# A change to a kernel

A Trainium2 kernel in raw Bass. Each change is traced through the code before it is run; then its result is given, and at the end why.

## The inputs

From the reference program:

~~~python
kernel_name = 'mk_xattn_ffn_d1_seqx_r2_a49de9'
~~~

The reference program's inputs, by name, type and shape:

~~~text
x: float32 [2, 2048, 512]
ctx_768: float32 [2, 77, 384]
L0_xattn_Wq: float32 [512, 512]
L0_xattn_Wk: float32 [384, 512]
L0_xattn_Wv: float32 [384, 512]
L0_xattn_Wo: float32 [512, 512]
L0_xattn_bo: float32 [512]
L0_ffn_gate_w: float32 [8, 512]
L0_ffn_w1: float32 [8, 512, 2048]
L0_ffn_w2: float32 [8, 2048, 512]
~~~

## The kernel

This version passes the check below. Parts that the changes do not touch are left out, as marked.

~~~python
import concourse.bass as bass
from concourse import mybir
from concourse.alu_op_type import AluOpType as ALU
from contextlib import ExitStack
import math
F32 = mybir.dt.float32
F32R = mybir.dt.float32r
BF16 = mybir.dt.bfloat16
U32 = mybir.dt.uint32
ACT = mybir.ActivationFunctionType
AX = mybir.AxisListType
P = 128
B, S, D = 2, 2048, 512
H, HD = 8, 64
J, CK = 77, 384
E, F = 8, 2048
CAP = 2 * S // E
KD, KC, KF = D // P, CK // P, F // P
# ... lines 19 to 22 left out
CH = [(c * P, min(P, HJ - c * P)) for c in range(-(-HJ // P))]
NCH = len(CH)
WC = NCH * P
TPB = 2
NT = S // P
NBLK = B * NT // TPB
COLS = B * E
CT = CAP // P
EPS = 1e-5
CAND = 3
ROUNDS = 15
# ... lines 34 to 36 left out
def xattn_expert_choice(nc, x, ctx, wq, wk, wv, wo, bo, gate_w, w1, w2, out):
# ... lines 38 to 43 left out
    with top:
# ... lines 45 to 113 left out
        ps = top.enter_context(nc.psum_tensor("ps", [P, 8, 512], F32))
# ... lines 115 to 130 left out
        G, GF = 4, KF // 4
# ... lines 132 to 135 left out
        BH = put("BH", 66560, [P, B, NCH, 2 * OC], F32R)
        BL = put("BL", 87360, [P, B, NCH, 2 * OC], F32R)
# ... lines 138 to 166 left out
        folds = [(kind, b, c) for kind, n in (("A", KD), ("B", NCH)) for b in range(B) for c in range(n)]
# ... lines 168 to 181 left out
        d_xn2 = [sem(f"d_xn2{i}") for i in range(2)]
        (v_st1, v_mv1, g_ve1, g_rs1, g_nb1, a_xn, p_xT, a_xTh, v_xTl, p_s, v_nmax, a_exp, v_rec, g_prob,
         p_tails, p_pT, a_tails, v_tails, a_pTh, v_pTl, p_o, v_x1, v_lg, g_nm2, a_sq2, g_var2, g_ve2, g_rs2, g_nb2, a_xn2, g_ring,
         g_sd, v_gmax, v_gsub, a_gexp, v_grec, v_gate) = (sem(n) for n in (
             "v_st1 v_mv1 g_ve1 g_rs1 g_nb1 a_xn p_xT a_xTh v_xTl p_s v_nmax a_exp v_rec g_prob "
             "p_tails p_pT a_tails v_tails a_pTh v_pTl p_o v_x1 v_lg g_nm2 a_sq2 g_var2 g_ve2 g_rs2 g_nb2 a_xn2 g_ring "
# ... lines 188 to 325 left out
        def act_fold(act, n):
            act.wait_ge(p_fold, n + 1)
            src, hi, _ = fold_bufs(n)
            nc.scalar.activation(hi, src, ACT.Copy).then_inc(e_hi, 1)
        def dve_fold(dve, n):
            dve.wait_ge(e_hi, n + 1)
            src, hi, lo = fold_bufs(n)
            nc.vector.tensor_tensor(lo, src, hi.bitcast(F32), ALU.subtract).then_inc(e_lo, 1)
        def act_setup(act):
# ... lines 335 to 337 left out
            for b in range(B):
                nc.scalar.activation(gate_cols(AH, b), gate_w_cols(), ACT.Copy).then_inc(e_gw, 1)
            for t in range(0, KD, 2):
                act.wait_ge(p_wqT, t + 1)
                nc.scalar.activation(wqT[:, t, :], ps[:, WQ_BANKS[t], :], ACT.Copy).then_inc(e_wqT[0], 1)
            for n in range(NA):
                act_fold(act, n)
                if n in (1, 3):
                    act.wait_ge(p_woT, n // 2 + 1)
                    nc.scalar.activation(woT[:, n - 1, :], ps[:, 6, :], ACT.Copy).then_inc(e_woT, 1)
        def dve_setup(dve):
# ... lines 349 to 357 left out
            nc.vector.tensor_scalar(gw_sb[:], gw_sb[:], gw_mean[:], None, ALU.subtract).then_inc(e_gcen, 1)
# ... lines 359 to 375 left out
            for m, (dst, step, bank) in enumerate(((kx, 0, 2), (vx, PAIR, 2))):
# ... lines 377 to 390 left out
                if m == 0:
                    dve_xTl(dve, 0)
                    dve.wait_ge(e_gw, B)
                    for b in range(B):
                        nc.vector.tensor_tensor(gate_cols(AL, b), gate_w_cols(), gate_cols(AH, b).bitcast(F32),
                                                ALU.subtract).then_inc(e_gwl, 1)
# ... lines 397 to 410 left out
        block_pTh = put("pTh", 108160, [P, TPB, NCH, P], F32R)
        block_pTl = put("pTl", 113280, [P, TPB, NCH, P], F32R)
        last_pTh = put("last_pTh", 151552, [P, TPB, NCH, P], F32R)
        last_pTl = put("last_pTl", 156672, [P, TPB, NCH, P], F32R)
# ... lines 415 to 421 left out
        LOOP = (4, NBLK // B)
        def steps(eng, body):
            for i in range(FIRST, LOOP[0]):
                body(i, i % 2, i // 2, lambda n: 0 <= n < NBLK)
            with eng.Fori(LOOP[0] // 2, LOOP[1] // 2, 1) as k:
                for u in range(2):
                    body(2 * k + u, u, k, lambda n: True)
            for i in range(LOOP[1], LAST + 1):
                body(i, i % 2, i // 2, lambda n: 0 <= n < NBLK)
        def transposed(i, has):
# ... lines 432 to 437 stand in the diff
            return ps[:, 2 * t:2 * t + 2, HALF:SC]
        def out_halves(t):
            return ps[:, 4 + 2 * t:6 + 2 * t, 0:D // 2]
        def gate_out_at(t):
            return ps[:, 4 + 2 * t:6 + 2 * t, D // 2:OC]
        def x_banks(n):
            return ps[:, 6:8, :] if isinstance(n, int) and n == 0 else ps[:, 0:2, :]
        (s_init, s_bits, s_cand, s_hit, s_cnt, s_tot, s_kept, s_thr, s_link, s_mask, s_before, s_placed,
         s_vals, h_hot, h_used, h_found, h_fsum, h_idx) = (sem(n) for n in (
             "s_init s_bits s_cand s_hit s_cnt s_tot s_kept s_thr s_link s_mask s_before s_placed "
             "s_vals h_hot h_used h_found h_fsum h_idx").split())
        SLOTS = 3
        GATED = NBLK // B + 1
        CHOICE = GATED + ROUNDS // SLOTS
        def at(i, n):
            return isinstance(i, int) and i == n
        def probs_at(i):
            return (last_pTh, last_pTl) if at(i, NBLK) else (block_pTh, block_pTl)
# ... lines 456 to 533 left out
        def dve_places(dve, b, m):
# ... lines 535 to 538 left out
            link(nc.vector.tensor_tensor(run2[:], run[:], sums.rearrange("p (c t) -> p c t", t=NT), ALU.subtract))
# ... lines 540 to 549 left out
        def dve_gate_parts(b):
            prob = probs[:, b]
            link(nc.vector.tensor_copy(gp[0][:], prob))
            link(nc.vector.tensor_tensor(rest1[:], prob, gp[0][:], ALU.subtract))
            link(nc.vector.tensor_copy(gp[1][:], rest1[:]))
            link(nc.vector.tensor_tensor(rest2[:], rest1[:], gp[1][:], ALU.subtract))
# ... lines 556 to 567 left out
        def dve_vals(b, e0, e1):
            n0, n1 = e0 * NT, e1 * NT
            shape = [P, n1 - n0, CT]
            def each(t):
                return t.unsqueeze(2).broadcast_to(shape)
            quarters = inq[:].rearrange("p c t q -> p (c t) q")[:, n0:n1, :]
            link(nc.vector.tensor_tensor(quarters, each(quarter[:].rearrange("p c t -> p (c t)")[:, n0:n1]),
                                         quarter_iota[:].unsqueeze(1).broadcast_to(shape), ALU.is_equal))
            numbers = [part_iota[:].broadcast_to([P, n1 - n0]), tile_iota[:, b].rearrange("p e t -> p (e t)")[:, n0:n1],
                       *(g[:].rearrange("p c t -> p (c t)")[:, n0:n1] for g in gp)]
            for v, number in enumerate(numbers):
                last = nc.vector.tensor_tensor(vals[:, b, e0:e1, :, v, :].rearrange("p c t q -> p (c t) q"),
                                               quarters, each(number), ALU.mult)
            last.then_inc(s_vals, 1)
# ... lines 582 to 598 left out
        def dve_found(dve, m, bank):
            c = LOOKUPS[m]
            dve.wait_ge(h_used, m + 1)
            nc.vector.tensor_copy(found[:].rearrange("p v q -> p (v q)"), choice(bank)[3]).then_inc(h_found, 1)
            dve.wait_ge(h_found, m + 1)
            nc.vector.tensor_tensor(fsum[:], found[:, 2, :], found[:, 3, :], ALU.add).then_inc(h_fsum, 1)
            nc.vector.scalar_tensor_tensor(out=flat_idx[:, bass.ds(c * CT, CT)], in0=found[:, 1, :], scalar=float(P),
                                           in1=found[:, 0, :], op0=ALU.mult, op1=ALU.add)
            dve.wait_ge(h_fsum, m + 1)
            nc.vector.tensor_tensor(flat_gate[:, bass.ds(c * CT, CT)], fsum[:], found[:, 4, :],
                                    ALU.add).then_inc(h_idx, 1)
        PLAIN = (0, 1, E, E + 1)
        NPE = len(PLAIN) // B
        LOOKUPS = PLAIN + tuple(b * E + e for e in range(NPE, E) for b in range(B))
        f_raw = [sem(f"f_raw{i}") for i in range(2)]
        (f_w1h, f_w2h, f_w1l, f_w2l, f_up, f_gelu, f_hh, f_h, f_down, f_out, f_tr, f_eTh, f_eTl, f_ya, f_yd, f_rows,
# ... lines 615 to 628 left out
        def sp_attention(sp):
            def step(i, u, has):
# ... lines 631 to 634 left out
                if has(i - 2):
# ... lines 636 to 639 left out
                    sp.dma_start(to2, XN2[:, u]).then_inc(d_xn2[u], 16)
# ... lines 641 to 674 left out
        def pool_mean2(pool, n):
# ... lines 676 to 679 left out
            pool.tensor_tensor(nm2[:], sum2[:], minus_over_d[:], ALU.mult).then_inc(g_nm2, 1)
        def pool_rstd2(pool, n):
# ... lines 682 to 690 left out
            pool.wait_ge(g_nm2, n + 1)
            pool.wait_ge(g_rs2, n + 1)
            pool.tensor_tensor(nb2[:], nm2[:], rs2[:], ALU.mult).then_inc(g_nb2, 1)
        def pool_gather(pool, i):
            c = PLAIN[i]
            pool.wait_ge(h_idx, i + 1)
            if i == 0:
                pool.wait_ge(a_xn, NBLK)
                for u in range(2):
                    pool.wait_ge(d_xn2[u], 16 * NBLK // B // 2)
# ... lines 701 to 707 left out
        def pool_attention(pool):
            def step(i, u, half, has):
                if at(i, NBLK):
# ... lines 711 to 726 left out
        def act_gate_exp(act, n):
            act.wait_ge(v_gsub, n + 1)
            act.wait_ge(g_rs2, n + 1)
            for t in range(TPB):
                last = nc.scalar.activation(gexp[:, t, :], gsub[:, t, :], ACT.Exp, scale=rs2[:, t:t + 1],
                                            accum_out=gsum[:, t:t + 1])
            last.then_inc(a_gexp, 1)
        def act_normalise(act, src, rs, nb, dst, ready, done, n, tiles=range(TPB)):
            act.wait_ge(ready, n + 1)
            for t in tiles:
                last = nc.scalar.activation(dst[:, t, :], src[:, t, :], ACT.Identity, bias=nb[:, t:t + 1],
                                            scale=rs[:, t:t + 1])
            if TPB - 1 in tiles:
                last.then_inc(done, 1)
        def act_squares(act, n, u):
            act.wait_ge(g_nm2, n + 1)
            for t in range(TPB):
                last = nc.scalar.activation(XN2[:, u, t, :], X1[:, u, t, :], ACT.Square, bias=nm2[:, t:t + 1],
                                            accum_out=ssq2[:, t:t + 1])
            last.then_inc(a_sq2, 1)
        def act_xTh(act, n):
            act.wait_ge(p_xT, n + 1)
            nc.scalar.activation(xTh[:], x_banks(n), ACT.Copy).then_inc(a_xTh, 1)
        def act_attention(act):
            def exp(i, t, u):
# ... lines 752 to 756 left out
                nc.scalar.activation(g1s[:, u, t, :].rearrange("p (h e) -> p h e", h=2), gate_scores_at(t), ACT.Copy,
                                     scale=ring[u][:, 2, t:t + 1])
                for h in range(H):
                    last = nc.scalar.activation(PR[:, t, h, :], tile_scores(t)[:, h // 4, h % 4, :], ACT.Exp,
                                                bias=nmax[:, t, h:h + 1], scale=-1.0,
                                                accum_out=ssum[:, t * H + h:t * H + h + 1])
                last.then_inc(a_exp, 1)
            def step(i, u, half, has):
                if has(i - 1):
                    pTh, _ = probs_at(i)
# ... lines 767 to 775 stand in the diff
                    act_squares(act, i - 2, u)
# ... lines 777 to 784 stand in the diff
                    act_gate_exp(act, i - 2)
                if has(i):
                    exp(i, 1, u)
                if has(i - 2):
                    act_normalise(act, X1[:, u], rs2, nb2, XN2[:, u], g_nb2, a_xn2, i - 2, (0,))
                if transposed(i, has):
                    act_xTh(act, i + 1)
                if has(i - 2):
                    act_normalise(act, X1[:, u], rs2, nb2, XN2[:, u], g_nb2, a_xn2, i - 2, (1,))
                if at(i, 0):
                    for n in range(NA, len(folds)):
                        act_fold(act, n)
# ... lines 797 to 805 stand in the diff
            last.then_inc(done, 1)
        def aggregate(st, mv, done):
            for t in range(TPB):
                last = nc.vector.bn_aggr(mv[:, t, :], st[:, t, :])
            last.then_inc(done, 1)
        def dve_gate_scores(dve, n):
            dve.wait_ge(v_lg, (n + 1) * TPB)
            nc.vector.tensor_reduce(gmax[:], glog[:], AX.X, ALU.max).then_inc(v_gmax, 1)
            dve.wait_ge(v_gmax, n + 1)
            nc.vector.tensor_tensor(gsub[:], glog[:], gmax[:].unsqueeze(2).broadcast_to([P, TPB, E]),
                                    ALU.subtract).then_inc(v_gsub, 1)
        def dve_gate(dve, n):
            dve.wait_ge(a_gexp, n + 1)
            nc.vector.reciprocal(grec[:], gsum[:]).then_inc(v_grec, 1)
            dve.wait_ge(v_grec, n + 1)
            b, pair = n // (NBLK // B), n % (NBLK // B) if isinstance(n, int) else n & (NBLK // B - 1)
            flat = probs[:].rearrange("p b e t -> p (b e t)")
            for t in range(TPB):
                to = b * (E * NT) + pair * TPB + t
                last = nc.vector.tensor_scalar(flat[:, bass.ds(to, E, step=NT)], gexp[:, t, :],
                                               grec[:, t:t + 1], None, ALU.mult)
            last.then_inc(v_gate, 1)
        def dve_x1(dve, n, t, u, loaded, stored):
            dve.wait_ge(p_o, n * TPB + t + 1)
            if t == 0:
# ... lines 831 to 836 stand in the diff
            if t == 0 and at(n, NBLK - 1):
                dve.wait_ge(v_gsub, n)
            nc.vector.tensor_tensor(glog[:, t].rearrange("p (h e) -> p h e", h=2), gate_out_at(t),
                                    g1s[:, u, t].rearrange("p (h e) -> p h e", h=2), ALU.add).then_inc(v_lg, 1)
        def dve_xTl(dve, n):
            dve.wait_ge(a_xTh, n + 1)
            nc.vector.tensor_tensor(xTl[:], x_banks(n), xTh[:].bitcast(F32), ALU.subtract).then_inc(v_xTl, 1)
        def dve_attention(dve):
            def reciprocal(i, t):
                dve.wait_ge(a_exp, 2 * i + t + 1)
                nc.vector.reciprocal(srec[:, t * H:(t + 1) * H],
                                     ssum[:, t * H:(t + 1) * H]).then_inc(v_rec, 1)
# ... lines 849 to 852 left out
            def step(i, u, half, has):
                if has(i - 2) and not at(i, NBLK):
                    dve_x1(dve, i - 2, 1, u, None, None)
                if at(i, NBLK):
                    dve_vals(0, 1, E // 2)
                pTh, pTl = probs_at(i)
                if has(i - 1):
                    dve.wait_ge(a_tails, i)
                    nc.vector.tensor_tensor(pTl[0:TAIL, :, NCH - 1, :], tails,
                                            pTh[0:TAIL, :, NCH - 1, :].bitcast(F32),
                                            ALU.subtract).then_inc(v_tails, 1)
                if round_at(i, 0) is not None:
                    dve_round(dve, 0, round_at(i, 0))
# ... lines 866 to 875 stand in the diff
                    dve_x1(dve, i - 2, 1, u, None, None)
                    for n in range(2):
                        dve_weights(dve, n)
                if has(i + 2):
                    dve.wait_ge(d_x[u], 16 * half + 32)
                    if has(i + 1):
                        dve.wait_ge(g_sd, i + 2)
                    nc.vector.bn_stats(st1[:, 0, :], XB[:, u, 0, :])
                if has(i):
                    maximum(i, 0)
                if at(i, 0):
# ... lines 887 to 894 left out
                if at(i, CHOICE + 1):
                    dve_vals(0, 0, 1)
                if has(i):
                    maximum(i, 1)
                if has(i + 2):
                    nc.vector.bn_stats(st1[:, 1, :], XB[:, u, 1, :]).then_inc(v_st1, 1)
                    dve.wait_ge(v_st1, i + 3)
                if has(i):
                    reciprocal(i, 0)
                if has(i + 2):
# ... lines 905 to 919 stand in the diff
                           16 * half - 16 + 16 * u if not isinstance(i, int) or i >= 3 else None)
                if transposed(i, has):
                    dve_xTl(dve, i + 1)
                if at(i, 0):
                    for n in range(NA, len(folds)):
                        dve_fold(dve, n)
                if at(i, GATED + 1):
                    dve_gate_parts(0)
                if at(i, CHOICE):
                    dve_chosen(dve, 0)
                if at(i, NBLK):
                    for k in range(KD):
                        dve_token_chunk(dve, 0, k, k)
                    dve_gate(dve, i - 2)
# ... lines 934 to 940 stand in the diff
                    last = nc.tensor.transpose(x_banks(n)[:, t, dk * P:(dk + 1) * P],
                                               XN[:, t, dk * P:(dk + 1) * P], ident[:])
            last.then_inc(p_xT, 1)
        def pe_gate_terms():
            for c in range(KD):
                for k in range(KD):
                    yield nc.tensor.matmul(ps[:, 6, c * E:(c + 1) * E], woT[:, c, k * P:(k + 1) * P], gwT[:, k, :],
                                           start=(k == 0), stop=(k == KD - 1))
        def pe_attention(pe):
            def three(psum, pairs):
                n = len(pairs)
                for k, (wh, wl, mh, ml) in enumerate(pairs):
# ... lines 953 to 956 left out
            def out_tile(i, t, between=None):
                n = i - 1
                if isinstance(n, int):
                    batch = n // (NBLK // B)
                    base = [(batch * NCH + c) * 2 * OC for c in range(NCH)]
                else:
                    base0 = pe.snap(n // (NBLK // B) * (NCH * 2 * OC))
                    base = [base0 + c * 2 * OC for c in range(NCH)]
                fh, fl = (m[:].rearrange("p b k n -> p (b k n)") for m in (BH, BL))
                pTh, pTl = probs_at(i)
                for h in range(2):
                    if h and between:
                        between()
                    last = three(ps[:, 4 + 2 * t + h, 0:OC],
                                 [(pTh[0:k, t, c, :], pTl[0:k, t, c, :],
                                   fh[0:k, bass.ds(base[c] + h * OC, OC)], fl[0:k, bass.ds(base[c] + h * OC, OC)])
                                  for c, (_, k) in enumerate(CH)])
                last.then_inc(p_o, 1)
# ... lines 975 to 989 left out
            def probs_T(i, has):
# ... lines 991 to 998 left out
                for t in range(TPB):
                    for c, (c0, n) in enumerate(CH[:-1]):
# ... lines 1001 to 1003 left out
            def step(i, u, half, has):
                if has(i):
                    pe.wait_ge(v_xTl, i + 1)
                if has(i - 1) and not at(i, NBLK):
                    if at(i, 1):
                        pe.wait_ge(e_lo, len(folds) - 1)
                    probs_T(i, has)
                if at(i, CHOICE + 1):
                    pe_before(pe, 0, 1)
                if at(i, 0):
                    pe.wait_ge(e_gwl, B)
                if has(i):
                    for t in range(TPB):
                        if at(i, 0):
                            pe.wait_ge(e_lo, NA - 1)
                        for part in range(2):
                            if has(i - 1) and (t, part) == (0, 1):
                                pe.wait_ge(v_tails, i)
                            if round_at(i, 0) is not None and (t, part) == (1, 0):
                                pe.wait_ge(v_lg, 2 * i - 2)
                                pe_round(pe, 0, round_at(i, 0))
                            if at(i, CHOICE + 1) and (t, part) == (1, 1):
                                pe.wait_ge(s_placed, 2)
                            scores(i, t, part)
                if round_at(i, 1) is not None:
                    pe_round(pe, 0, round_at(i, 1))
                if has(i - 1):
# ... lines 1031 to 1037 stand in the diff
                    pe_xT(i + 1)
                if at(i, 0):
                    pe.wait_ge(e_lo, NA)
                    pe.wait_ge(e_wog, 1)
                    pe.wait_ge(e_gdiag, 1)
                    pe.wait_ge(d_bo, 32)
                    for n in range(NA, len(folds)):
                        if n == NA + 2:
                            pe.wait_ge(a_exp, 2)
                        pe_fold(pe, n)
# ... lines 1048 to 1056 stand in the diff
                    def between():
                        if round_at(i, 2) is not None:
                            pe.wait_ge(a_exp, 2 * i + 2)
                            pe_round(pe, 0, round_at(i, 2))
                        if at(i, CHOICE):
                            pe.wait_ge(a_exp, 2 * i + 2)
# ... lines 1063 to 1068 stand in the diff
        S1, S2, S3 = 3, 5, 3
        w2h = put("w2h", 86016, [P, S2, D], F32R)
        w2l = put("w2l", 96256, [P, S2, D], F32R)
        w1h = put("w1h", 106496, [P, S1, KD, P], F32R)
        w1l = put("w1l", 112640, [P, S1, KD, P], F32R)
        first_w1h, first_w1l, first_w2h, first_w2l = (
            [put(f"{name}_{n}", 43008 + 4096 * m + 2048 * n, shape, F32R) for n in range(2)]
            for m, (name, shape) in enumerate((("first_w1h", [P, KD, P]), ("first_w1l", [P, KD, P]),
                                               ("first_w2h", [P, D]), ("first_w2l", [P, D]))))
        def w1_at(n):
            return (first_w1h[n][:], first_w1l[n][:]) if n < 2 else (w1h[:, n % S1], w1l[:, n % S1])
# ... lines 1080 to 1087 left out
        NS = E - NPE
        NG = NS * G
# ... lines 1090 to 1118 left out
        ND = B * CT
        F_ORDER = ((0, 2, 1, 3), (1, 3, 0, 2))
        T_SUMS = (TT2, TT3, TT1, TT4)
        T_BANKS = ((5, 6), (7, 1))
        T_AT = (54, 56, 58, 60)
        s_raw1 = [sem(f"s_raw1_{i}") for i in range(2)]
        s_raw2 = [sem(f"s_raw2_{i}") for i in range(2)]
        (s_prod, s_u1, s_c11, s_u2, s_u7, s_c22, s_c21, s_gelu, s_hid, s_sum, s_Wh, s_Wl, s_v2h, s_v2l, s_dn, s_ev, s_tr, s_Ta,
         s_T2, s_Td, s_Th, s_Tl, s_rows, s_scat) = (sem(f"s_{n}") for n in (
             "prod u1 c11 u2 u7 c22 c21 gelu hid sum Wh Wl v2h v2l dn ev tr Ta T2 Td Th Tl rows scat").split())
        def w_block(n, idx):
            k = {A11: 0, A12: 2, A22: 2, -1: 0}[idx]
# ... lines 1131 to 1139 stand in the diff
        TURNS_1 = tuple(range(KF // 2 + 3, KF - 1))
        HOTS = [q for q in range(VALS_AT + 1, 3 * KF + 4)
                if q % KF == KF - 1 or (q % KF > 1 and q % 2 == int(q < 2 * KF))]
        HOT_AT = {1: 4, **{m: HOTS[m - 2] for m in range(2, len(LOOKUPS))}}
        FOUND_AT = {1: 6, **{m: q + 1 for m, q in HOT_AT.items() if m > 1}}
        hot_of = {q: m for m, q in HOT_AT.items()}
        found_of = {q: m for m, q in FOUND_AT.items()}
        def turn(n):
            i, f = divmod(n, KF)
            turns = TURNS_1 if i == 1 else TURNS
            return turns.index(f) if i + 1 < len(PLAIN) and f in turns else None
        def sp_experts(sp):
            for gg in range(2, G * len(PLAIN)):
                sp_weights(sp, gg)
            for n in range(NG):
                e, g = NPE + n // G, n % G
                if n < 2:
                    sp.wait_ge(f_w2l, NPL - GF * (1 - n))
                else:
                    sp.wait_ge(s_Wl, NPR * (n - 2) + 3)
                    sp.wait_ge(s_sum, 4 * (n - 1))
                sp.dma_start(w1_raw[:, n % 2], group_w1(e, g)).then_inc(s_raw1[n % 2], 16)
# ... lines 1162 to 1167 stand in the diff
                if i:
                    pool.wait_ge(f_scat, i * CT * 16)
                for q in range(CT):
                    if q < CT // 2:
                        pool.wait_ge(f_yd, i * (CT // 2) + q + 1)
                    else:
                        pool.wait_ge(f_ya, i * (CT // 2) + q - CT // 2 + 1)
                    pool.indirect_dma_start(out=out_rows,
                                            out_offset=bass.IndirectOffsetOnAxis(ap=tok_idx[:, c, q:q + 1], axis=0),
                                            in_=Y[:, q, :], in_offset=None, compute_op=ALU.add,
# ... lines 1178 to 1189 left out
            def scatter_pair(x, j):
                c, q = j // CT * E + NPE + x, j % CT
                if j == 0 and x:
                    pool.wait_ge(s_scat, 16 * ND * x)
                elif j == 0:
                    pool.wait_ge(f_scat, 16 * CT * len(PLAIN))
                pool.wait_ge(s_ev, ND * (x * G + G - 1) + j + 1)
                pool.indirect_dma_start(out=out_rows,
                                        out_offset=bass.IndirectOffsetOnAxis(ap=tok_idx[:, c, q:q + 1], axis=0),
                                        in_=YS[:, j, :], in_offset=None, compute_op=ALU.add,
                                        ).then_inc(s_scat, 16)
            def t_low(x, j):
                for m, idx in enumerate(T_SUMS):
                    pool.wait_ge(s_Th, 4 * (2 * x + j) + m + 1)
                    pool.tensor_tensor(Tl[:, idx, j], Tf[:, idx, j], Th[:, idx, j].bitcast(F32),
                                       ALU.subtract).then_inc(s_Tl, 1)
            pool_mean2(pool, NBLK - 1)
            pool_rstd2(pool, NBLK - 1)
            for u in range(2):
                pool.wait_ge(d_xn2[u], 16 * NBLK // 2)
# ... lines 1210 to 1216 left out
            t_low(0, 0)
            t_low(0, 1)
            scatter(len(PLAIN) - 1)
            for n in range(NG):
                x, g = divmod(n, G)
                if g == 0 and x + 1 < NS:
                    gather_pair(x + 1, 0)
                    gather_pair(x + 1, 1)
                if g == G - 1:
                    for j in range(ND):
# ... lines 1227 to 1233 stand in the diff
                act.wait_ge(f_raw[gg % 2], 32 * (gg // 2 + 1))
            if n >= 2 + S1:
                act.wait_ge(f_up, n - S1 + 1)
            nc.scalar.activation(w1_at(n)[0], w1_raw[:, gg % 2, :, j * P:(j + 1) * P], ACT.Copy).then_inc(f_w1h, 1)
            if n >= 2 + S2:
                act.wait_ge(f_down, n - S2 + 1)
            nc.scalar.activation(w2_at(n)[0], w2_raw[:, gg % 2, j, :], ACT.Copy).then_inc(f_w2h, 1)
        def dve_weights(dve, n):
            gg, j = divmod(n, GF)
            dve.wait_ge(f_w1h, n + 1)
            nc.vector.tensor_tensor(w1_at(n)[1], w1_raw[:, gg % 2, :, j * P:(j + 1) * P],
                                    w1_at(n)[0].bitcast(F32), ALU.subtract).then_inc(f_w1l, 1)
            dve.wait_ge(f_w2h, n + 1)
            nc.vector.tensor_tensor(w2_at(n)[1], w2_raw[:, gg % 2, j, :], w2_at(n)[0].bitcast(F32),
                                    ALU.subtract).then_inc(f_w2l, 1)
        def act_token_chunk(act, i, k, bank):
            act.wait_ge(f_tr, i * KD + k + 1)
            nc.scalar.activation(eTh[i % 2][:, k, :], ps[:, bank, :], ACT.Copy).then_inc(f_eTh, 1)
        def dve_token_chunk(dve, i, k, bank):
            dve.wait_ge(f_eTh, i * KD + k + 1)
            nc.vector.tensor_tensor(eTl[i % 2][:, k, :], ps[:, bank, :], eTh[i % 2][:, k, :].bitcast(F32),
                                    ALU.subtract).then_inc(f_eTl, 1)
        def pe_token_chunk(pe, i, k, bank):
            if k == 0:
                pe.wait_ge(f_rows, 16 * CT * (i + 1))
            if bank == 6:
                pe.wait_ge(f_eTl, i * KD + k)
            for c in range(CT):
                last = nc.tensor.transpose(ps[:, bank, c * P:(c + 1) * P],
                                           rows_in[0][:, c, k * P:(k + 1) * P], ident[:])
            last.then_inc(f_tr, 1)
        def act_experts(act):
            def slot(n):
                if n + 2 < NPL:
                    act_weights(act, n + 2)
                act.wait_ge(f_up, n + 1)
# ... lines 1270 to 1277 stand in the diff
                    act_token_chunk(act, (n - 1) // KF + 1, k, 6)
                if n - 1 in T_AT:
                    t_stage(0, T_AT.index(n - 1), (6, 7))
                if n == T_AT[1] + 2:
                    t_high(0, 0)
                if n == T_AT[3] + 1:
                    for idx in W_ORDER[0:3]:
                        w_high(0, idx)
                if n == T_AT[3] + 2:
                    t_high(0, 1)
# ... lines 1288 to 1292 left out
            def t_stage(x, s, banks):
                j = s // 2
                act.wait_ge(s_tr, 4 * x + s + 1)
                if s % 2 == 0:
                    nc.scalar.activation(Th[:, B11, j], ps[:, banks[0], :], ACT.Copy)
                    nc.scalar.activation(Tf[:, TT3, j], ps[:, banks[1], :], ACT.Copy).then_inc(s_Ta, 1)
                else:
                    nc.scalar.activation(Th[:, B21, j], ps[:, banks[0], :], ACT.Copy)
                    nc.scalar.activation(Th[:, B22, j], ps[:, banks[1], :], ACT.Copy).then_inc(s_Ta, 1)
            def t_high(x, j):
                act.wait_ge(s_Td, 4 * x + 2 * j + 2)
                for idx in T_SUMS:
                    nc.scalar.activation(Th[:, idx, j], Tf[:, idx, j], ACT.Copy).then_inc(s_Th, 1)
            def w_high(n, idx):
# ... lines 1307 to 1315 left out
                nc.scalar.activation(Wh[:, idx], src, ACT.Copy).then_inc(s_Wh, 1)
            def w2_high(n, fs):
                if fs[0] == 0:
                    act.wait_ge(s_raw2[n % 2], 16 * (n // 2 + 1))
                    if n:
                        act.wait_ge(s_dn, ND * n)
                    else:
                        act.wait_ge(f_down, NPL)
                for f in fs:
                    nc.scalar.activation(v2h[:, f], w2_raw[:, n % 2, f, :], ACT.Copy).then_inc(s_v2h, 1)
# ... lines 1326 to 1342 left out
            def keep_u2(n, q):
                act.wait_ge(s_prod, NU * n + 5 + 2 * q)
                nc.scalar.activation(u2[:, q], ps[:, ALPHA[q], :], ACT.Copy).then_inc(s_u2, 1)
            def keep_u1(n, q):
                act.wait_ge(s_prod, NU * n + 1 + 2 * q)
                act.wait_ge(s_c11, 2 * n + q)
                nc.scalar.activation(u1[:], ps[:, ALPHA[q], :], ACT.Copy).then_inc(s_u1, 1)
            def keep_u7(n, q):
                act.wait_ge(s_prod, NU * n + 6 + 3 * q)
                act.wait_ge(s_c22, 2 * n + q)
                nc.scalar.activation(u7[:], ps[:, GAMMA[q], :], ACT.Copy).then_inc(s_u7, 1)
            def group(n):
# ... lines 1355 to 1369 left out
                last = g == G - 1 and x + 1 < NS
# ... lines 1371 to 1383 left out
            for n in range(NPL):
                slot(n)
                if n % KF == KF - 1:
                    i = n // KF
                    if i:
                        act.wait_ge(f_scat, 16 * CT * i)
                    for c in range(CT // 2, CT):
# ... lines 1391 to 1394 left out
                        nc.scalar.activation(Y[:, c, :], ps[:, c, :], ACT.Copy,
# ... lines 1396 to 1398 left out
        def dve_experts(dve):
            def slot(n):
# ... lines 1401 to 1405 left out
                nc.vector.tensor_copy(hh[:, n % S3], hf[:, n % 2, :]).then_inc(f_hh, 1)
                dve.wait_ge(f_hh, n + 1)
                nc.vector.tensor_tensor(hl[:, n % S3], hf[:, n % 2, :], hh[:, n % S3].bitcast(F32),
                                        ALU.subtract).then_inc(f_h, 1)
                k = turn(n - 1)
                if k is not None:
                    dve_token_chunk(dve, (n - 1) // KF + 1, k, 6)
                if n - 1 in T_AT:
                    t_stage(0, T_AT.index(n - 1), (6, 7))
                if n in found_of:
# ... lines 1416 to 1422 stand in the diff
                if n == CHOICE_AT:
                    dve_masks(dve, 1)
                if n == CHOICE_AT + 1:
                    dve_chosen(dve, 1)
                if n == CHOICE_AT + 2:
                    dve_places(dve, 1, 1)
                    dve_rows(dve, 1)
                if n == CHOICE_AT + 3:
                    dve_gate_parts(1)
                if n == VALS_AT:
                    dve_vals(1, 0, E)
# ... lines 1434 to 1442 left out
            def t_stage(x, s, banks):
# ... lines 1444 to 1446 left out
                if s % 2 == 0:
                    nc.vector.tensor_tensor(Tl[:, B11, j], x0, Th[:, B11, j].bitcast(F32), ALU.subtract)
                    nc.vector.tensor_tensor(Tf[:, TT1, j], Tf[:, TT3, j], x0, ALU.subtract).then_inc(s_Td, 1)
                else:
                    dve.wait_ge(s_Td, 4 * x + s)
                    nc.vector.tensor_tensor(Tf[:, TT2, j], x1, Tf[:, TT1, j], ALU.subtract).then_inc(s_T2, 1)
                    nc.vector.tensor_tensor(Tl[:, B21, j], x0, Th[:, B21, j].bitcast(F32), ALU.subtract)
                    nc.vector.tensor_tensor(Tl[:, B22, j], x1, Th[:, B22, j].bitcast(F32), ALU.subtract)
                    nc.vector.tensor_tensor(Tf[:, TT3, j], x1, Tf[:, TT3, j], ALU.subtract)
                    dve.wait_ge(s_T2, 2 * x + j + 1)
                    nc.vector.tensor_tensor(Tf[:, TT4, j], x0, Tf[:, TT2, j], ALU.subtract).then_inc(s_Td, 1)
            def w_sum(n, idx):
# ... lines 1459 to 1464 left out
                elif idx == SS2:
                    dve.wait_ge(s_sum, 4 * n + 1)
                    one, two, op = Wf[:, SS1], a11, ALU.subtract
                elif idx == SS4:
                    dve.wait_ge(s_sum, 4 * n + 2)
                    one, two, op = a12, Wf[:, SS2], ALU.subtract
                else:
                    one, two, op = a11, a21, ALU.subtract
                nc.vector.tensor_tensor(Wf[:, idx], one, two, op).then_inc(s_sum, 1)
            def w_low(n, idx):
# ... lines 1475 to 1480 left out
                nc.vector.tensor_tensor(Wl[:, idx], src, Wh[:, idx].bitcast(F32), ALU.subtract).then_inc(s_Wl, 1)
            def w2_low(n, fs):
                for f in fs:
                    dve.wait_ge(s_v2h, GF * n + f + 1)
                    nc.vector.tensor_tensor(v2l[:, f], w2_raw[:, n % 2, f, :], v2h[:, f].bitcast(F32),
                                            ALU.subtract).then_inc(s_v2l, 1)
# ... lines 1487 to 1499 left out
            def low(n, m):
                b, f = HIDDEN[m]
                dve.wait_ge(s_gelu, ND * n + m + 1)
                nc.vector.tensor_tensor(hlS[:, b, f], hfS[:, b, f], hhS[:, b, f].bitcast(F32),
                                        ALU.subtract).then_inc(s_hid, 1)
            def evict(n, j):
# ... lines 1506 to 1508 left out
                dve.wait_ge(s_dn, ND * n + j + 1)
                if g == 0:
                    if j == 0 and x:
                        dve.wait_ge(s_scat, 16 * ND * x)
# ... lines 1513 to 1515 left out
                else:
                    if j == 0:
                        dve.wait_ge(s_ev, ND * n)
                    nc.vector.scalar_tensor_tensor(out=YS[:, j], in0=src, scalar=gate, in1=YS[:, j],
                                                   op0=ALU.mult, op1=ALU.add).then_inc(s_ev, 1)
            def group(n):
                x, g = divmod(n, G)
                more, last = n + 1 < NG, g == G - 1 and x + 1 < NS
# ... lines 1524 to 1565 left out
                for j in range(5, ND):
                    evict(n, j)
            for n in range(NPL):
                slot(n)
                if n % KF == KF - 1:
                    i = n // KF
                    if i:
                        dve.wait_ge(f_scat, 16 * CT * i)
                    for c in range(CT // 2):
                        dve.wait_ge(f_out, i * (CT - 1) + c + 1)
                        nc.vector.tensor_scalar(Y[:, c, :], ps[:, c, :], tok_gate[:, PLAIN[i], c:c + 1],
                                                None, ALU.mult).then_inc(f_yd, 1)
            for n in range(NG):
                group(n)
        def pe_experts(pe):
# ... lines 1581 to 1593 stand in the diff
                    nc.tensor.matmul(ps[:, 4 + n % 2, :], wh, tl, start=False, stop=False)
                    last = nc.tensor.matmul(ps[:, 4 + n % 2, :], wl, th, start=False, stop=(k == KD - 1))
                last.then_inc(f_up, 1)
            def down(n):
                f = n % KF
                pe.wait_ge(f_h, n + 1)
                pe.wait_ge(f_w2l, n + 1)
                for c in range(CT):
                    th, tl = (t[:, n % S3, c * P:(c + 1) * P] for t in (hh, hl))
                    wh, wl = w2_at(n)
                    nc.tensor.matmul(ps[:, c, :], th, wh, start=(f == 0), stop=False)
                    nc.tensor.matmul(ps[:, c, :], th, wl, start=False, stop=False)
                    last = nc.tensor.matmul(ps[:, c, :], tl, wh, start=False, stop=(f == KF - 1))
                    if f == KF - 1 and c < CT - 1:
                        last.then_inc(f_out, 1)
                last.then_inc(f_down, 1)
            def slot(n):
                up(n)
                if n in COUNTS_AT:
                    pe_round(pe, 1, COUNTS_AT.index(n))
# ... lines 1614 to 1620 left out
                if n % KF >= 2:
                    down(n - 2)
                if turn(n) is not None:
                    pe_token_chunk(pe, n // KF + 1, turn(n), 6)
                if n in T_AT:
                    t_stage(0, T_AT.index(n), (6, 7))
                if n % KF == KF - 1:
                    down(n - 1)
                    down(n)
            def t_stage(x, s, banks):
                k = s // 2 + 2 * (s % 2)
                if s == 0:
                    pe.wait_ge(s_rows, 16 * ND * (x + 1))
                if x == 0:
                    if s == 0:
                        pe.wait_ge(h_idx, len(LOOKUPS))
                        pe.wait_ge(f_eTl, KD * len(PLAIN))
                    else:
                        pe.wait_ge(s_Td, s)
                elif s == 1:
                    pe.wait_ge(s_gelu, ND * G * x)
# ... lines 1642 to 1648 left out
            def product(n, m):
# ... lines 1650 to 1661 left out
                if idx == A11:
                    if n:
                        pe.wait_ge(s_gelu, ND * (n - 1) + 6 + 2 * q)
                    elif q == 0:
                        pe.wait_ge(f_gelu, NPL)
                if idx == A12 and q == 1:
                    if n:
                        pe.wait_ge(s_ev, ND * (n - 1) + 6)
# ... lines 1670 to 1689 left out
            def down_chunk(n, j, t):
# ... lines 1691 to 1693 left out
                if t == 0:
                    if j < 2 and n:
                        pe.wait_ge(s_ev, ND * (n - 1) + 7 + j)
                    elif j < 2:
                        pe.wait_ge(f_ya, CT // 2 * len(PLAIN) - 1 + j)
                    elif j >= 3:
                        pe.wait_ge(s_ev, ND * n + j - 2)
                if c == 0:
                    pe.wait_ge(s_hid, ND * n + HIDDEN.index((b, f)) + 1)
# ... lines 1703 to 1711 left out
            def group(n):
# ... lines 1713 to 1720 left out
                for j in range(2, ND):
                    if g == G - 1 and x + 1 < NS and 2 <= j < 6:
# ... lines 1723 to 1772 left out
~~~

## The check

Each version is built for the chip and then run in the instruction-level simulator with its race detector on. The run must end, and the outputs must be finite and agree with the reference within bounds. A version can fail by a data race, a semaphore race, a deadlock, NaN or inf, wrong values, a read of memory that it has not written, or a refusal by the build. The simulator fills memory that was never written with NaN and refuses most reads of bytes that still belong to an earlier tile. The race detector takes semaphore waits and drains, with what follows from them, as order. Queue order serves between TensorE's matmuls and transposes, except in the row-tile case below; on another engine it does not order a compute instruction's write after an earlier compute instruction's read, whatever the distance. It also counts as data races, when nothing orders them, two engines on one PSUM bank and 32-partition quadrant, reads included; two matmuls from different row tiles of one tiling mode into one bank and quadrant; and two Pool instructions in which different Q7 cores both read or both write the same 16 partitions, the cores being counted from each operand's start partition. A wait on an engine's compute instruction covers its earlier compute instructions. Most reads of SBUF or PSUM bytes last written under another tensor's name are refused, padding included.

## Change 1, to the kernel above

~~~diff
--- before.py
+++ after.py
@@ -432,6 +432,10 @@
             return has(i + 1) and not at(i, -1)
         def tile_scores(t):
             return ps[:, 2 * t:2 * t + 2, 0:HALF].rearrange("p s (h j) -> p s h j", j=J)
+        def transposed_parts(i):
+            return (slice(0, 1), slice(1, 2)) if at(i, NBLK) else (slice(0, TPB),)
+        def transposed_at(tiles):
+            return ps[:, 4 + tiles.start:4 + tiles.stop, :].rearrange("p t (c q) -> p t c q", q=P)
         TAIL = CH[-1][1]
         tails = ps[0:TAIL, 1:3, SC:SC + P]
         def gate_scores_at(t):
@@ -767,9 +771,12 @@
                     act.wait_ge(p_tails, i)
                     nc.scalar.activation(pTh[0:TAIL, :, NCH - 1, :], tails, ACT.Copy).then_inc(a_tails, 1)
                     act.wait_ge(p_pT, i)
-                    nc.scalar.activation(pTh[:, :, 0:NCH - 1, :],
-                                         ps[:, 4:6, :].rearrange("p t (c q) -> p t c q", q=P),
-                                         ACT.Copy).then_inc(a_pTh, 1)
+                    for tiles in transposed_parts(i):
+                        nc.scalar.activation(pTh[:, tiles, 0:NCH - 1, :], transposed_at(tiles),
+                                             ACT.Copy).then_inc(a_pTh, 1)
+                if at(i, NBLK):
+                    for n in range(2):
+                        act_weights(act, n)
                 if has(i - 2):
                     if not isinstance(i, int) or i >= 4:
                         act.wait_ge(d_xn2[u], 16 * half - 16)
@@ -777,8 +784,6 @@
                 if has(i):
                     exp(i, 0, u)
                 if at(i, NBLK):
-                    for n in range(2):
-                        act_weights(act, n)
                     for k in range(KD):
                         act_token_chunk(act, 0, k, k)
                 if has(i - 2):
@@ -797,9 +802,6 @@
                 if has(i + 2):
                     act_normalise(act, XB[:, u], rs1, nb1, XN, g_nb1, a_xn, i + 2)
             steps(act, step)
-            act.wait_ge(d_xn2[(NBLK - 1) % 2], 16 * (NBLK // 2 - 1))
-            act_squares(act, NBLK - 1, (NBLK - 1) % 2)
-            act_gate_exp(act, NBLK - 1)
         def stats(src, st, done):
             for t in range(TPB):
                 last = nc.vector.bn_stats(st[:, t, :], src[:, t, :])
@@ -831,6 +833,8 @@
                 dve.wait_ge(d_xr[u], loaded)
                 if stored is not None:
                     dve.wait_ge(d_x1[u], stored)
+                if at(n, NBLK - 1):
+                    dve.wait_ge(g_nm2, n)
             nc.vector.scalar_tensor_tensor(out=X1[:, u, t].rearrange("p (h d) -> p h d", h=2), in0=out_halves(t),
                                            scalar=1.0, in1=XR[:, u, t].rearrange("p (h d) -> p h d", h=2),
                                            op0=ALU.mult, op1=ALU.add, accum_out=sum2[:, t:t + 1]).then_inc(v_x1, 1)
@@ -866,10 +870,11 @@
                 if at(i, CHOICE + 1):
                     dve_places(dve, 0, 1)
                 if has(i - 1):
-                    dve.wait_ge(a_pTh, i)
-                    nc.vector.tensor_tensor(pTl[:, :, 0:NCH - 1, :],
-                                            ps[:, 4:6, :].rearrange("p t (c q) -> p t c q", q=P),
-                                            pTh[:, :, 0:NCH - 1, :].bitcast(F32), ALU.subtract).then_inc(v_pTl, 1)
+                    for m, tiles in enumerate(transposed_parts(i)):
+                        dve.wait_ge(a_pTh, i + m)
+                        nc.vector.tensor_tensor(pTl[:, tiles, 0:NCH - 1, :], transposed_at(tiles),
+                                                pTh[:, tiles, 0:NCH - 1, :].bitcast(F32),
+                                                ALU.subtract).then_inc(v_pTl, 1)
                 if at(i, CHOICE + 1):
                     dve_rows(dve, 0)
                 if at(i, NBLK):
@@ -905,15 +910,16 @@
                     aggregate(st1, mv1, v_mv1)
                 if at(i, CHOICE + 1):
                     dve_one_hot(0)
+                if at(i, CHOICE + 1):
+                    reciprocal(i, 1)
+                    dve_found(dve, 0, 0)
                 if has(i - 2) and not at(i, NBLK):
                     dve_gate(dve, i - 2)
-                if at(i, CHOICE + 1):
-                    dve_found(dve, 0, 0)
                 if round_at(i, 2) is not None:
                     dve_round(dve, 0, round_at(i, 2))
                 if at(i, CHOICE):
                     dve_masks(dve, 0)
-                if has(i):
+                if has(i) and not at(i, CHOICE + 1):
                     reciprocal(i, 1)
                 if has(i - 1):
                     dve_x1(dve, i - 1, 0, 1 - u, 16 * half + 16 * u,
@@ -934,7 +940,6 @@
             steps(dve, step)
             dve_x1(dve, NBLK - 1, 1, (NBLK - 1) % 2, None, None)
             dve_gate_scores(dve, NBLK - 1)
-            dve_vals(0, E // 2, E)
         def pe_xT(n):
             for t in range(TPB):
                 for dk in range(KD):
@@ -1031,7 +1036,10 @@
                     if at(i, 1):
                         pe.wait_ge(e_lo, len(folds))
                     pe.wait_ge(v_pTl, i)
-                    out_tile(i, 0)
+                    def second_tile():
+                        if at(i, NBLK):
+                            pe.wait_ge(v_pTl, i + 1)
+                    out_tile(i, 0, second_tile)
                 if transposed(i, has):
                     pe.wait_ge(a_xn, i + 2)
                     pe.wait_ge(a_exp, 2 * i + 1)
@@ -1048,9 +1056,6 @@
                 if at(i, CHOICE + 1):
                     pe.wait_ge(a_exp, 2 * i + 1)
                     pe_lookup(pe, 0, 0)
-                if at(i, NBLK):
-                    for k in range(KD):
-                        pe_token_chunk(pe, 0, k, k)
                 if has(i - 1):
                     if has(i - 2):
                         pe.wait_ge(v_lg, 2 * i - 2)
@@ -1063,6 +1068,9 @@
                             pe_before(pe, 0, 0)
                         if at(i, NBLK - 1):
                             probs_T(i + 1, has)
+                        if at(i, NBLK):
+                            for k in range(KD):
+                                pe_token_chunk(pe, 0, k, k)
                     out_tile(i, 1, between)
             steps(pe, step)
         NPL = len(PLAIN) * KF
@@ -1131,9 +1139,9 @@
             half = {A11: 0, A12: 0, A22: 1, -1: 1}[idx]
             raw = w1_raw[:, n % 2].rearrange("p k (q two f) -> p k q two f", two=2, f=P)
             return raw[:, k:k + 2, :, half, :]
-        ROUNDS_AT = tuple(range(2, KF + 1))
+        ROUNDS_AT = tuple(range(3, KF + 2))
         assert len(ROUNDS_AT) == ROUNDS
-        COUNTS_AT = tuple(q + 2 if q == KF else q + 1 for q in ROUNDS_AT)
+        COUNTS_AT = tuple(q + 1 for q in ROUNDS_AT)
         CHOICE_AT = COUNTS_AT[-1]
         VALS_AT = CHOICE_AT + 4
         TURNS = tuple(range(KF // 2, KF, 2))
@@ -1162,6 +1170,7 @@
                 if n >= 2:
                     sp.wait_ge(s_v2l, GF * (n - 1))
                 sp.dma_start(w2_raw[:, n % 2], group_w2(e, g)).then_inc(s_raw2[n % 2], 16)
+            sp.wait_ge(s_scat, 16 * ND * NS)
         def pool_experts(pool):
             def scatter(i):
                 c = PLAIN[i]
@@ -1227,7 +1236,6 @@
                         scatter_pair(x, j)
                         if x + 1 < NS and j in (3, 5):
                             t_low(x + 1, j // 2 - 1)
-            pool.wait_ge(s_scat, 16 * ND * NS)
         def act_weights(act, n):
             gg, j = divmod(n, GF)
             if j == 0:
@@ -1270,8 +1278,12 @@
                 if n >= 2:
                     act.wait_ge(f_h, n - 1)
                 nc.scalar.activation(hf[:, n % 2, :], ps[:, 4 + n % 2, :], ACT.Gelu).then_inc(f_gelu, 1)
+                u = (NBLK - 1) % 2
                 if n == 0:
-                    u = (NBLK - 1) % 2
+                    act.wait_ge(d_xn2[u], 16 * (NBLK // 2 - 1))
+                    act_squares(act, NBLK - 1, u)
+                if n == 2:
+                    act_gate_exp(act, NBLK - 1)
                     act_normalise(act, X1[:, u], rs2, nb2, XN2[:, u], g_nb2, a_xn2, NBLK - 1)
                 k = turn(n - 1)
                 if k is not None:
@@ -1416,7 +1428,9 @@
                     dve_found(dve, found_of[n], BANK[1])
                 if n in hot_of:
                     dve_one_hot(hot_of[n])
-                if n == 1:
+                if n == 2:
+                    dve_vals(0, E // 2, E)
+                if n == 3:
                     dve_gate(dve, NBLK - 1)
                 if n in ROUNDS_AT:
                     dve_round(dve, 1, ROUNDS_AT.index(n))
@@ -1581,13 +1595,13 @@
             def up(n):
                 i, f = divmod(n, KF)
                 pe.wait_ge(f_w1l, n + 1)
-                if f == 0:
-                    pe.wait_ge(f_eTl, (i + 1) * KD)
                 if n < 2:
                     pe.wait_ge(v_lg, NBLK * TPB - 1)
                 if n >= 2:
                     pe.wait_ge(f_gelu, n - 1)
                 for k in range(KD):
+                    if f == 0:
+                        pe.wait_ge(f_eTl, i * KD + k + 1)
                     th, tl = eTh[i % 2][:, k, :], eTl[i % 2][:, k, :]
                     wh, wl = (w[:, k, :] for w in w1_at(n))
                     nc.tensor.matmul(ps[:, 4 + n % 2, :], wh, th, start=(k == 0), stop=False)
~~~

### Trace

**Step 1. Hunks in order.**
- `transposed_parts`, `transposed_at`: views of PSUM banks 4 and 5, per tile at step NBLK = 16.
- ACT step: the `pTh` copy is split at 16, with one more `a_pTh`; `act_weights(0..1)` moves ahead of `act_squares(14)`. The tail calls squares(15) and gate_exp(15) leave `act_attention`.
- `dve_x1`: adds a wait `g_nm2 >= n` for n = 15.
- DVE step: the `pTl` subtract is split, with one more `v_pTl`. At step 15, `reciprocal(15,1)` and `dve_found` move ahead of `dve_gate(13)`. `dve_vals(0, 4, 8)` leaves the tail.
- PE step: `second_tile` waits `v_pTl`; token chunks move into `between()` of `out_tile(16,1)`, banks 0 to 3.
- `ROUNDS_AT` becomes 3..17 and `COUNTS_AT` 4..18.
- The final `s_scat` wait goes from Pool to SP.
- ACT slots 0 and 2 take squares(15), gate_exp(15) and the normalise; DVE slot 2 takes `dve_vals`, slot 3 `dve_gate(15)`.
- `up`: `f_eTl` is waited per k.

**Step 2. Split copy, counts and banks.** Steps 1..15 give `a_pTh` and `v_pTl` 15 each; step 16 gives 16 and 17. DVE waits `a_pTh` 16, then 17. PE waits `v_pTl` 16, then 17 inside `out_tile` at h = 1. Bank 4 holds chunks 0..3 of tile 0, bank 5 those of tile 1. `out_tile(16,0)` writes bank 4+h and reads only t = 0 of `pTh`. Can PE meet ACT or DVE in one bank? While PE writes bank 4, both readers are on bank 5, and bank 5 is written after `v_pTl` 17. ACT on bank 5 beside DVE on bank 4 uses different banks, which the Trainium skill's PSUM page allows. Tile 1's `pTh` and `pTl` are read in `out_tile(16,1)`, after 17. In all other steps there is one part and m = 0, so the old count holds.

**Step 3. Token chunks in `between()`.** They write banks 0..3. Old readers there include exp(15), the tails copy and subtract, and found(0). DVE's `v_pTl` 16 follows its tails subtract, its `found`, and `a_pTh` 16; ACT's `a_pTh` 16 follows exp(15) and its tails copy. PE has waited for it. `down(0)` in slot 2 overwrites banks 0..3; `up(0)` has by then waited `f_eTl` 1, 2, 3 and 4, so both readers are finished. Each k reads `eTh` and `eTl` chunk k only, after count k+1.

**Step 4. Does step 16 hang?** PE: out_tile(16,0), `v_lg` 30, bank 6, chunks (`f_rows` 64), bank 7. DVE: `v_pTl` 16 and 17, x1(14,1) giving `v_lg` 30, weights 0 and 1, x1(15,0) on `p_o` 31, token chunks, gate(14). `p_o` 31 precedes the chunks on PE. ACT: weights, squares(14) on `g_nm2` 15, token chunks, gate_exp(14). x1(15,0) now needs `g_nm2` 15, which follows x1(14,1), earlier on DVE. `f_rows` comes from Pool's gather, which needs `h_idx` 1 and blocks 0..7 stored. No printed line closes a ring.

**Step 5. Why the `g_nm2` wait matters.** x1(15,0) writes `sum2[:,0]`, which Pool's mean2(14) reads. Earlier, ACT's weights followed squares(14), so `f_w1h` carried that order to DVE. With the weights moved forward the chain is gone, and `if at(n, NBLK - 1): dve.wait_ge(g_nm2, n)` with n = 15 restores it.

**Step 6. ACT weights moved forward.** They write 43008..47104 and 51200..55296. ACT has waited `p_pT` 16, which covers every earlier PE read. What attention tensor lay in those bytes is in left-out lines; a tensor read by x1(14,1) would be exposed, but none is shown there.

**Step 7. The removed tail on ACT.** squares(15) used to hold ACT through `g_nm2` 16, hence `p_o` 32, before slot 0. Now slot 0 opens with `act_weights(2)`, whose printed conditions add no wait, and the printed lines leave open whether PE may still be in bank 7 of out_tile(16,1) reading BH and BL. Do the bytes meet? BH is 66560..87360 and BL 87360..108160, 10400 bytes per batch. Block 15 reads batch 1: 76960..87360 and 97760..108160. `w1h[2]` is 110592..112640, clear of both; it lies in `block_pTh`, last read in step 15. `w2_at` is left out; the wait `f_down, n - S2 + 1` fits slot n % 5 = 2, giving 90112..92160, batch 0's BL, dead since block 7. `act_weights(3)` writes `w1h[0]`, 106496..108544, inside batch 1, but ACT has then passed `f_up` 1, which PE raises after out_tile(16,1). DVE's `w2l[2]`, 100352..102400, is inside batch 1 as well; x1(15,1) has waited for `p_o` 32.

**Step 8. Squares, gate_exp and normalise in slots 0 and 2.** squares(15) waits `d_xn2[1]` 112 (seven stores, blocks 1..13) and `g_nm2` 16. Pool's rstd2(15) needs these squares; slot 0's Gelu needs `f_up` 1, which needs gather 0, already issued by then. gate_exp(15) waits `v_gsub` 16, which follows gate(14), the last reader of `gexp` and `gsum`. Normalise writes `XN2` over the squares after `g_nb2` 16, which descends from them. The block 15 store and Pool's `d_xn2` 128 follow slot 2; the first need of gather 1 is PE slot 8, and weights group 2 is first used in ACT slot 6.

**Step 9. DVE slots 2 and 3.** `dve_vals(0,4,8)` stays third to raise `s_vals` and precedes hot 1 in slot 4. `gp` and `quarter` are rewritten for batch 1 only at slots 20 to 21. gate(15) waits `a_gexp` 16 from ACT slot 2, which needs `f_up` 3 and `f_h` 1, both ahead of DVE slot 3.

**Step 10. gate(15) then `dve_round(1,0)` in one slot.** The round reads `probs[:,1]` just written. The Vector page says consecutive DVE ops do not make such a read safe. Formerly slot 2's `f_hh` wait stood between. Now only a wait inside `dve_round` can, and that body is left out. `v_gate` is raised by every gate and no printed line waits on it, so its wait is in unprinted lines or nowhere. This one stays open.

**Step 11. Rounds.** 3..17 has 15 entries, so the assert holds; `CHOICE_AT` stays 18 and the later tables do not move. PE's count 13 in slot 17 needs DVE round 13 in slot 16, which needs `up(16)` and the `f_out` counts from PE slot 15. Round 14 in slot 17 is counted in PE slot 18, and DVE's masks(1) come in slot 18.

**Step 12. Step 15 order, and the end.** `reciprocal(15,1)` waits `a_exp` 32; exp(15,1) needs maximum(15,1), which is earlier. `found(0)` waits for PE's lookup, which needs `a_exp` 31 and earlier DVE work. SP's last wait is 16·8·6 = 768, equal to all pair scatters.

**Step 13. Weighing.** No printed line yields a fault. The riskiest accesses are round 0's read of `probs` after gate(15), unclosed in print, and ACT's early `w2h[2]` write, closed by the batch offsets. The matching additions (`g_nm2`, `second_tile`) point to orders kept whole. The forecast is a pass, with a data race as the likeliest failure.

Verdict before the run: it passes the check (chance of passing: 73 in 100).

### Result

The version passed the check. It also gave the right result on a Trainium2 chip.

## Why change 1 passed

A near version failed with a data race:

~~~text
RaceCondition: Single-core race (core 0)
WRITE(sum2_85) without proper synchronization with prior op READ(sum2_85) which is Pool instruction #231, but this WRITE is only synchronized with Pool instructions through #225.
Prior Instruction I-962 :  PL TensorTensor wait:S[g_nb2]>=14 out=[dt.float32@nm2_87_set:[[2, 128], [1, 2]]] in=[dt.float32@sum2_85_set:[[2, 128], [1, 2]], dt.float32@minus_over_d_84_set:[[2, 128], [1, 2]]] op=AluOpType.mult  update:S[g_nm2]++1
[cut]
~~~

From that version to this one:

~~~diff
--- before.py
+++ after.py
@@ -834,4 +834,6 @@
                 if stored is not None:
                     dve.wait_ge(d_x1[u], stored)
+                if at(n, NBLK - 1):
+                    dve.wait_ge(g_nm2, n)
             nc.vector.scalar_tensor_tensor(out=X1[:, u, t].rearrange("p (h d) -> p h d", h=2), in0=out_halves(t),
                                            scalar=1.0, in1=XR[:, u, t].rearrange("p (h d) -> p h d", h=2),
~~~

The easiest order to lose was on `sum2`. In `dve_x1`, block 15's tile 0 writes `sum2[:,0]` through `accum_out`, while Pool's mean for block 14 reads all of `sum2`.

Before the change, ACT at step 16 ran `act_squares(act, i - 2, u)`, which waits `g_nm2` >= 15, and then `act_weights`. DVE's `dve_weights` waited on `f_w1h` ahead of `dve_x1(15, 0)`, so that chain carried the order. The change moves `act_weights` ahead of the squares. `f_w1h` then no longer says anything about Pool's read.

The near version differs only by lacking `if at(n, NBLK - 1): dve.wait_ge(g_nm2, n)`. Its message names Pool #231, which waits `g_nb2` >= 14, reads `sum2` and increments `g_nm2`: the mean of block 14. The DVE write was ordered only through Pool #225. That mean raises `g_nm2` to 15, and the new wait asks for exactly 15.

The deciding rule is the checker's, seen in the message: a write on one engine after a read on another needs a semaphore chain covering that read. The Trainium skill's overview likewise says engines are unsynchronised except through semaphores. The full version gave the right result on the chip; the near version was not run there.

The trace in hindsight. The forecast was right. Step 5 decided it: it found the lost `f_w1h` chain and closed it with `g_nm2` at 15, the fault the near version shows. Step 13 ranked the `probs` read and `w2h[2]` as riskier and mentioned `g_nm2` only in passing.

No step's conclusion is found false. One detail of step 7 is loose: `w1h[0]`, 106496..108544, is not wholly inside batch 1's BL, which ends at 108160; its last 384 bytes lie in `block_pTh`, last read in step 15, so the order it gives still holds.

Steps 6, 7, 10 and 11 rested partly on left-out lines: the tensor formerly at 43008..55296, `w2_at`, and the body of `dve_round`. The pass settles for the checker that `probs` is ordered between `dve_gate(15)` and round 0, though no printed line shows how, and that the early weight writes meet no unordered reader.

To carry over. When work on one engine is moved ahead of a wait it used to follow, list every other engine that took its order from that work's semaphore, and check that each write reusing a small buffer such as `sum2` still has a wait covering the last read.
